# A change to a kernel

A Trainium2 kernel in Tile for eight cores. Each change is traced through the code before it is run; then its result is given, and at the end why.

## The inputs

From the reference program:

~~~python
kernel_name = 'mk_flamingo_gated_d1_seqx_r4_667d55'
~~~

The reference program's inputs, by name, type and shape, before any split over the cores:

~~~text
x: bfloat16 [8, 112, 256]
ctx_1024: bfloat16 [8, 375, 256]
g_xattn: bfloat16 [1]
g_ffn: bfloat16 [1]
L0_xattn_Wq: bfloat16 [256, 256]
L0_xattn_bq: bfloat16 [256]
L0_xattn_Wk: bfloat16 [256, 256]
L0_xattn_bk: bfloat16 [256]
L0_xattn_Wv: bfloat16 [256, 256]
L0_xattn_bv: bfloat16 [256]
L0_xattn_Wo: bfloat16 [256, 256]
L0_xattn_bo: bfloat16 [256]
L0_ffn_gate_w: bfloat16 [256, 8]
L0_ffn_gate_b: bfloat16 [8]
L0_ffn_sw1: bfloat16 [1, 256, 512]
L0_ffn_sb1: bfloat16 [1, 512]
L0_ffn_sw2: bfloat16 [1, 256, 256]
L0_ffn_sb2: bfloat16 [1, 256]
L0_ffn_rw1: bfloat16 [8, 256, 512]
L0_ffn_rb1: bfloat16 [8, 512]
L0_ffn_rw2: bfloat16 [8, 256, 256]
L0_ffn_rb2: bfloat16 [8, 256]
~~~

## The kernel

This version passes the check below.

~~~python
import concourse.bass as bass
import concourse.tile as tile
from concourse import mybir
from concourse.libnrt import PhysicalAddress, get_dma_mask_from_physical, logical_to_physical_core_id
BF = mybir.dt.bfloat16
F32 = mybir.dt.float32
ALU = mybir.AluOpType
ACT = mybir.ActivationFunctionType
AX = mybir.AxisListType
ET = mybir.EngineType
S = 112
D = 256
H = 16
BIG = -1.0e30
def input_shard_spec():
    b = ("core_a", "core_b", "hbm")
    return {"x": (b, None, None), "ctx_1024": (b, None, None)}
def bcast(ap, n, at):
    dims = [list(d) for d in ap.ap]
    dims.insert(at, [0, n])
    return bass.AP(ap.tensor, ap.offset, dims)
def kernel(tc: tile.TileContext, ins: dict, outs: list) -> None:
    nc = tc.nc
    x, ctx, out = ins["x"], ins["ctx_1024"], outs[0]
    W = lambda n: ins["L0_xattn_" + n]
    Fw = lambda n: ins["L0_ffn_" + n]
    with (
        tc.sbuf_pool(name="sb", bufs=1) as sb,
        tc.psum_pool(name="ps", bufs=1) as pp,
    ):
        cnt = [0]
        def ps(bank, shape, dt=F32):
            cnt[0] += 1
            return pp.tile(shape, dt, tag=f"b{bank}", name=f"ps{cnt[0]}")
        def t(shape, dt, name):
            return sb.tile(shape, dt, name=name)
        V, A, P, T = nc.vector, nc.scalar, nc.gpsimd, nc.tensor
        x_sb = t([S, D], BF, "x_sb")
        c_sb = t([S, D], BF, "c_sb")
        wq = t([128, 2, D], BF, "wq")
        wk = t([128, 2, D], BF, "wk")
        wv = t([128, 2, D], BF, "wv")
        wo = t([128, 2, D], BF, "wo")
        rp = t([128, D], BF, "rp")
        bqr = t([128, 128], BF, "bqr")
        bkr = t([128, 128], BF, "bkr")
        gx = t([128, 2], BF, "gx")
        gw = t([128, 2, 8], BF, "gw")
        gb = t([S, 8], BF, "gb")
        b1 = t([128, 512], BF, "b1")
        b2 = t([128, D], BF, "b2")
        w1s = t([128, 2, 512], BF, "w1s")
        w2s = t([128, 2, 256], BF, "w2s")
        w1r = [t([128, 2, 2, 512], BF, f"w1r{i}") for i in range(4)]
        w2r = [t([128, 2, 2, 256], BF, f"w2r{i}") for i in range(4)]
        w1 = lambda e: w1s if e == 8 else w1r[e // 2][:, e % 2]
        w2 = lambda e: w2s if e == 8 else w2r[e // 2][:, e % 2]
        ident = t([128, 128], BF, "ident")
        identf = t([128, 128], F32, "identf")
        mask = t([S, S], BF, "mask")
        lneps = t([S, 1], F32, "lneps")
        va = t([S, H, 17], BF, "va")
        wqT = t([128, 2, 4, 4, 32], BF, "wqT")
        wkT = t([128, 2, 4, 4, 32], BF, "wkT")
        cw = t([S, 128], BF, "cw")
        kpf = lambda a: a.rearrange("(k p) f -> p k f", p=128)
        padrow = lambda r: r[0:4, :].rearrange("g (j d) -> g j d", j=4)[:, :, 0:16]
        row = lambda a: a.rearrange("(o n) -> o n", o=1)
        expert = lambda n, i: Fw(n)[2 * i:2 * i + 2].rearrange("e (k p) f -> p e k f", p=128)
        hot = lambda i, n=S: ident[:, i:i + 1].to_broadcast([128, n])
        with tc.manual_schedule(engines={ET.PE, ET.Activation, ET.DVE, ET.Pool, ET.SP}):
            nc.sync.dma_start(out=x_sb[:], in_=x[0])
            nc.sync.dma_start(out=c_sb[:], in_=ctx[0, :S, :])
            nc.sync.dma_start(out=wk[:], in_=kpf(W("Wk")[:, :]))
            nc.sync.dma_start(out=wq[:], in_=kpf(W("Wq")[:, :]))
            nc.sync.dma_start(out=wv[:], in_=kpf(W("Wv")[:, :]))
            nc.sync.dma_start(out=wo[:], in_=kpf(W("Wo")[:, :]))
            wz = t([128, 128], BF, "wz")
            V.memset(wz[:], 0.0)
            V.memset(ident[:], 1.0)
            V.memset(bkr[:], 0.0)
            V.memset(bqr[:], 0.0)
            V.memset(mask[:], 0.0)
            V.memset(rp[:], 0.0)
            V.memset(lneps[:], 1e-5)
            A.preload_act_table_set("natural_log_exp_and_others")
            for w in (wkT, wqT):
                V.memset(w[:].rearrange("p k g j d -> p (k g j) d")[:, :, 16:32], 0.0)
            V.memset(b1[:], 0.0)
            V.memset(b2[:], 0.0)
            P.affine_select(out=ident[:], in_=ident[:], compare_op=ALU.is_equal, fill=0.0, base=0, pattern=[[-1, 128]], channel_multiplier=1)
            P.affine_select(out=mask[:], in_=mask[:], compare_op=ALU.is_ge, fill=BIG, base=0, pattern=[[-1, S]], channel_multiplier=1)
            P.dma_start(out=padrow(bkr), in_=W("bk")[:].rearrange("(j g d) -> g j d", j=4, g=4))
            P.dma_start(out=padrow(bqr), in_=W("bq")[:].rearrange("(j g d) -> g j d", j=4, g=4))
            P.dma_start(out=rp[0:1, :], in_=row(W("bv")[:]))
            P.dma_start(out=rp[1:2, :], in_=row(W("bo")[:]))
            P.dma_start(out=gx[:, 0:1], in_=ins["g_xattn"][:].partition_broadcast(128))
            P.dma_start(out=gx[:, 1:2], in_=ins["g_ffn"][:].partition_broadcast(128))
            nc.sync.dma_start(out=gw[:], in_=kpf(Fw("gate_w")[:, :]))
            nc.sync.dma_start(out=gb[:], in_=Fw("gate_b")[:].partition_broadcast(S))
            nc.sync.dma_start(out=b1[0:8, :], in_=Fw("rb1")[:, :])
            nc.sync.dma_start(out=b1[8:9, :], in_=Fw("sb1")[:, :])
            nc.sync.dma_start(out=b2[0:8, :], in_=Fw("rb2")[:, :])
            nc.sync.dma_start(out=b2[8:9, :], in_=Fw("sb2")[:, :])
            for i in range(4):
                nc.sync.dma_start(out=w1r[i][:], in_=expert("rw1", i))
            nc.sync.dma_start(out=w1s[:], in_=kpf(Fw("sw1")[0]))
            for i in range(4):
                nc.sync.dma_start(out=w2r[i][:], in_=expert("rw2", i))
            nc.sync.dma_start(out=w2s[:], in_=kpf(Fw("sw2")[0]))
            mone = t([128, 2], F32, "mone")
            P.memset(mone[:], -1.0)
            P.memset(va[:, :, 16:17], 1.0)
            P.memset(cw[:], 0.0)
            P.tensor_copy(out=identf[:], in_=ident[:])
            every = t([S, 8, D], BF, "every")
            P.memset(every[:], 0.0)
            avg = t([128, 128], BF, "avg")
            gbh = t([S, 8], F32, "gbh")
            P.tensor_scalar(out=gbh[:], in0=gb[:], scalar1=0.5, scalar2=None, op0=ALU.mult)
            P.memset(avg[:], 0.5 / D)
            I = ident[:S, :S]
            def dummy(p, src):
                T.matmul(p[:], lhsT=src, rhs=bcast(src[:, 0:S], 4, 1), start=True, stop=True, skip_group_check=True)
            pd = ps(4, [128, 4, S])
            for _ in range(3):
                dummy(pd, wz[:])
            sS = [ps(j, [S, 4, S]) for j in range(4)]
            def masked(j):
                T.matmul(sS[j][:], lhsT=I, rhs=bcast(mask[:], 4, 1), start=True, stop=False, skip_group_check=True)
            masked(0)
            masked(1)
            def tr2(bank, src):
                p = ps(bank, [128, 2, S], BF)
                for k in range(2):
                    T.transpose(p[:, k, :], src[:, k * 128:(k + 1) * 128], I)
                return p
            def wtrans(bank, w, i):
                p = ps(bank, [128, D], BF)
                for o in range(2):
                    T.transpose(p[:, o * 128:(o + 1) * 128], w[:, o, i * 128:(i + 1) * 128], ident[:])
                return p
            def wtcopy(f, wT, i, p):
                f(out=wT[:, i, :, :, 0:16], in_=p[:].rearrange("p (j g d) -> p g j d", j=4, g=4))
            def wtrans2(bank, w):
                p = ps(bank, [128, 2, D], BF)
                for i in range(2):
                    for o in range(2):
                        T.transpose(p[:, i, o * 128:(o + 1) * 128], w[:, o, i * 128:(i + 1) * 128], ident[:])
                return p
            def proj(bank, wT, src, off, gs):
                p = ps(bank, [128, len(gs), S])
                for k in range(2):
                    for n, g in enumerate(gs):
                        T.matmul(p[:, n, :], lhsT=wT[:, k, g].rearrange("p j d -> p (j d)"), rhs=src[:, k, :], start=(k == 0 and n == 0), stop=False, skip_group_check=True)
                for n, g in enumerate(gs):
                    T.matmul(p[:, n, :], lhsT=off[:], rhs=hot(g), start=False, stop=(n == len(gs) - 1), skip_group_check=True)
                return p
            st = t([S, 6], F32, "sta")
            mv = t([S, 2], F32, "mva")
            lv = t([S, 1], F32, "lva")
            rs = t([S, 1], F32, "rsa")
            V.bn_stats(out=st[:], in_=x_sb[:])
            V.bn_aggr(out=mv[:], in_=st[:])
            A.activation(out=lv[:], in_=mv[:, 1:2], func=ACT.Ln, bias=lneps[:])
            A.activation(out=rs[:], in_=lv[:], func=ACT.Exp, scale=-0.5)
            cT = t([128, 2, S], BF, "cT")
            xT = t([128, 2, S], BF, "xT")
            kT = t([128, 4, S], BF, "kT")
            qT = t([128, 4, S], BF, "qT")
            wvT = t([128, 2, D], BF, "wvT")
            woT = t([128, 2, D], BF, "woT")
            xn = t([S, D], BF, "xn")
            tg = t([128, 2], F32, "tg")
            pc = tr2(4, c_sb)
            V.tensor_copy(out=cT[:], in_=pc[:])
            masked(2)
            p0 = wtrans(5, wk, 0)
            p1 = wtrans(6, wk, 1)
            wtcopy(A.copy, wkT, 1, p1)
            V.tensor_scalar(out=xn[:], in0=x_sb[:], scalar1=mv[:, 0:1], scalar2=rs[:], op0=ALU.subtract, op1=ALU.mult)
            wtcopy(V.tensor_copy, wkT, 0, p0)
            p2 = wtrans(7, wq, 0)
            p3 = wtrans(4, wq, 1)
            px = tr2(5, xn)
            V.tensor_copy(out=xT[:], in_=px[:])
            wtcopy(V.tensor_copy, wqT, 0, p2)
            wtcopy(A.copy, wqT, 1, p3)
            pk = proj(6, wkT, cT, bkr, range(4))
            A.copy(out=kT[:], in_=pk[:])
            pwv = wtrans2(7, wv)
            V.tensor_copy(out=wvT[:], in_=pwv[:])
            pq0 = proj(4, wqT, xT, bqr, (0, 1))
            pq1 = proj(5, wqT, xT, bqr, (2, 3))
            V.tensor_copy(out=qT[:, 0:2], in_=pq0[:])
            A.copy(out=qT[:, 2:4], in_=pq1[:])
            pv = ps(7, [S, D])
            for k in range(2):
                T.matmul(pv[:], lhsT=cT[:, k, :], rhs=wvT[:, k, :], start=(k == 0), stop=False)
            T.matmul(pv[:], lhsT=hot(0), rhs=rp[:], start=False, stop=True)
            V.tensor_copy(out=va[:, :, 0:16], in_=pv[:].rearrange("p (h d) -> p h d", d=16))
            masked(3)
            tT = {}
            for g in range(4):
                for j in range(4):
                    r = slice(32 * j, 32 * j + 16)
                    T.matmul(sS[j][:, g, :], lhsT=qT[r, g, :], rhs=kT[r, g, :], start=False, stop=(g == 3), skip_group_check=True)
            for j, b in enumerate((6, 7, 4, 5)):
                tT[j] = ps(b, [S, 4, S])
            for g in range(4):
                for j in range(4):
                    r = slice(32 * j, 32 * j + 16)
                    T.matmul(tT[j][:, g, :], lhsT=kT[r, g, :], rhs=qT[r, g, :], start=(g == 0), stop=False, skip_group_check=True)
            def maskedT(j):
                T.matmul(tT[j][:], lhsT=mask[:], rhs=bcast(I, 4, 1), start=False, stop=False, skip_group_check=True)
            maskedT(0)
            maskedT(1)
            A.activation(out=tg[:], in_=gx[:], func=ACT.Exp, scale=2.0)
            bsel = t([128, S], BF, "bsel")
            P.tensor_scalar(out=tg[:], in0=tg[:], scalar1=1.0, scalar2=None, op0=ALU.add)
            P.tensor_tensor(out=tg[:], in0=tg[:], in1=mone[:], op=ALU.pow)
            P.tensor_scalar(out=tg[:], in0=tg[:], scalar1=-2.0, scalar2=1.0, op0=ALU.mult, op1=ALU.add)
            P.tensor_scalar(out=bsel[:], in0=hot(1), scalar1=tg[:, 0:1], scalar2=None, op0=ALU.mult)
            negm = t([S, 4, 4], BF, "negm")
            def rowmax(j):
                V.tensor_reduce(out=negm[:, j, :], in_=sS[j][:], axis=AX.X, op=ALU.max, negate=True)
            for j in range(4):
                rowmax(j)
            pT = t([S, 4, 4, S], BF, "pT")
            ao = t([S, H, 16], BF, "ao")
            rden = t([S, H, 1], F32, "rden")
            aoT = t([128, 2, S], BF, "aoT")
            def shift(j):
                for g in range(4):
                    T.matmul(tT[j][:, g, :], lhsT=negm[:, j, g:g + 1].to_broadcast([S, S]), rhs=I, start=False, stop=(g == 3), skip_group_check=True)
                A.activation(out=pT[:, j], in_=tT[j][:], func=ACT.Exp, scale=0.25)
            def av(j):
                po = ps(j, [S, 4, 17])
                for g in range(4):
                    T.matmul(po[:, g, :], lhsT=pT[:, j, g, :], rhs=va[:, 4 * j + g, :], start=True, stop=True, skip_group_check=True)
                hs = slice(4 * j, 4 * j + 4)
                V.reciprocal(out=rden[:, hs], in_=po[:, :, 16:17])
                V.scalar_tensor_tensor(out=ao[:, hs], in0=po[:, :, 0:16], scalar=tg[:S, 0:1], in1=rden[:, hs].to_broadcast([S, 4, 16]), op0=ALU.mult, op1=ALU.mult)
            def aot(b, bank, copy):
                p = ps(bank, [128, S], BF)
                T.transpose(p[:], ao[:].rearrange("p h d -> p (h d)")[:, b * 128:(b + 1) * 128], I)
                copy(out=aoT[:, b, :], in_=p[:])
            order = [0, 1, 2, 8, 3, 4, 5, 6, 7]
            banks = [6, 5, 3, 0, 1, 6, 5, 3, 0]
            ph = {}
            def bias(i):
                if i not in ph:
                    ph[i] = ps(banks[i], [128, 4, S])
                for j in range(4):
                    T.matmul(ph[i][:, j, :], lhsT=b1[:, j * 128:(j + 1) * 128], rhs=hot(order[i]), start=(j == 0), stop=False, skip_group_check=True)
            shift(0)
            maskedT(2)
            shift(1)
            maskedT(3)
            av(0)
            shift(2)
            av(1)
            shift(3)
            pwo = wtrans2(6, wo)
            A.copy(out=woT[:], in_=pwo[:])
            av(2)
            pout = [ps(b, [S, D]) for b in (7, 4)]
            def residual(p):
                T.matmul(p[:], lhsT=I, rhs=x_sb[:], start=True, stop=False)
                T.matmul(p[:], lhsT=bsel[:], rhs=rp[:], start=False, stop=False)
            def wout(b):
                for p in pout:
                    T.matmul(p[:], lhsT=aoT[:, b, :], rhs=woT[:, b, :], start=False, stop=(b == 1))
            residual(pout[0])
            av(3)
            residual(pout[1])
            aot(0, 1, A.copy)
            pm = ps(0, [128, 5, 9])
            for k in range(2):
                T.matmul(pm[:, 0, 0:8], lhsT=avg[:], rhs=gw[:, k, :], start=(k == 0), stop=False, skip_group_check=True)
            for j in range(4):
                T.matmul(pm[:, 1 + j, :], lhsT=b1[:, j * 128:(j + 1) * 128], rhs=ident[:, 0:9], start=False, stop=(j == 3), skip_group_check=True)
            gw32 = t([128, 2, 8], F32, "gw32")
            b1T = t([128, 4, 9], F32, "b1T")
            wout(0)
            aot(1, 2, V.tensor_copy)
            bias(0)
            bias(1)
            wout(1)
            dummy(ph[1], ident[:])
            bias(1)
            x1 = t([S, D], F32, "x1")
            st = t([S, 6], F32, "stb")
            mv = t([S, 2], F32, "mvb")
            lv = t([S, 1], F32, "lvb")
            rs = t([S, 1], F32, "rsb")
            A.copy(out=x1[:], in_=pout[1][:])
            V.bn_stats(out=st[:], in_=pout[0][:])
            V.bn_aggr(out=mv[:], in_=st[:])
            A.activation(out=lv[:], in_=mv[:, 1:2], func=ACT.Ln, bias=lneps[:])
            A.activation(out=rs[:], in_=lv[:], func=ACT.Exp, scale=-0.5)
            px1 = ps(2, [128, 2, S])
            for k in range(2):
                T.transpose(px1[:, k, :], x1[:, k * 128:(k + 1) * 128], identf[:S, :S])
            V.scalar_tensor_tensor(out=gw32[:], in0=gw[:], scalar=0.5, in1=bcast(pm[:, 0, 0:8], 2, 1), op0=ALU.mult, op1=ALU.subtract)
            V.tensor_copy(out=b1T[:], in_=pm[:, 1:5, :])
            x1T = t([128, 2, S], F32, "x1T")
            A.copy(out=x1T[:], in_=px1[:])
            A.preload_act_table_set("silu_and_others")
            bias(2)
            yn = t([S, D], BF, "yn")
            V.tensor_scalar(out=yn[:], in0=x1[:], scalar1=mv[:, 0:1], scalar2=rs[:], op0=ALU.subtract, op1=ALU.mult)
            bias(3)
            dummy(ph[3], ident[:])
            bias(3)
            py = tr2(1, yn)
            yT = t([128, 2, S], BF, "yT")
            V.tensor_copy(out=yT[:], in_=py[:])
            z = ps(2, [S, 8])
            for k in range(2):
                T.matmul(z[:], lhsT=x1T[:, k, :], rhs=gw32[:, k, :], start=(k == 0), stop=(k == 1))
            lg = t([S, 8], F32, "lg")
            V.scalar_tensor_tensor(out=lg[:], in0=z[:], scalar=rs[:], in1=gbh[:], op0=ALU.mult, op1=ALU.add)
            pf = [pout[0][:, 0:128], pout[1][:, 128:256]]
            hs = {}
            COLS = (4, 5, 6, 7, 8)
            def mm1(i):
                e = order[i]
                fresh = i in COLS
                if fresh:
                    ph[i] = ps(banks[i], [128, 4, S])
                elif i not in ph:
                    bias(i)
                for j in range(4):
                    for k in range(2):
                        T.matmul(ph[i][:, j, :], lhsT=w1(e)[:, k, j * 128:(j + 1) * 128], rhs=yT[:, k, :], start=(fresh and j == 0 and k == 0), stop=(j == 3 and k == 1), skip_group_check=True)
            def silu(i):
                hs[i] = t([128, 2, S], BF, f"sl{i}")
                if i in COLS:
                    for j in range(2):
                        A.activation(out=hs[i][:, j, :], in_=ph[i][:, j, :], func=ACT.Silu, bias=b1T[:, j, order[i]:order[i] + 1])
                else:
                    A.activation(out=hs[i][:], in_=ph[i][:, 0:2, :], func=ACT.Silu)
            def hmul(i):
                h = t([128, 2, S], BF, f"h{i}")
                if i in COLS:
                    for j in range(2):
                        V.scalar_tensor_tensor(out=h[:, j, :], in0=ph[i][:, 2 + j, :], scalar=b1T[:, 2 + j, order[i]:order[i] + 1], in1=hs[i][:, j, :], op0=ALU.add, op1=ALU.mult)
                elif order[i] == 8:
                    V.scalar_tensor_tensor(out=h[:], in0=ph[i][:, 2:4, :], scalar=tg[:, 1:2], in1=hs[i][:], op0=ALU.mult, op1=ALU.mult)
                else:
                    V.tensor_tensor(out=h[:], in0=ph[i][:, 2:4, :], in1=hs[i][:], op=ALU.mult)
                hs[i] = h
            cwb = t([128, 8, S], BF, "cwb")
            cwT = t([128, S], BF, "cwT")
            def wmul(i, eng=None):
                h2 = t([128, 2, S], BF, f"hw{i}")
                (eng or V).tensor_tensor(out=h2[:], in0=hs[i][:], in1=bcast(cwb[:, order[i], :], 2, 1), op=ALU.mult)
                hs[i] = h2
            def cwB(q, bank):
                p = ps(bank, [128, 4, S])
                for e in range(4):
                    T.matmul(p[:, e, :], lhsT=cw[:, 4 * q + e:4 * q + e + 1].to_broadcast([S, 128]), rhs=I, start=True, stop=True, skip_group_check=True)
                A.copy(out=cwb[:, 4 * q:4 * q + 4, :], in_=p[:])
            def mm2(i, last=False):
                for k in range(2):
                    for n in range(2):
                        T.matmul(pf[n], lhsT=hs[i][:, k, :], rhs=w2(order[i])[:, k, n * 128:(n + 1) * 128], start=False, stop=(last and k == 1), skip_group_check=True)
            mx = t([S, 8], F32, "mx")
            V.max(out=mx[:], in_=lg[:])
            th = t([S, 8], F32, "th")
            mm1(0)
            A.activation(out=th[:], in_=lg[:], func=ACT.Tanh, scale=-1.0, bias=mx[:, 0:1])
            silu(0)
            sel = t([S, 8], F32, "sel")
            V.tensor_scalar(out=sel[:], in0=lg[:], scalar1=mx[:, 1:2], scalar2=tg[:S, 1:2], op0=ALU.is_ge, op1=ALU.mult)
            V.tensor_copy(out=cw[:, 8:9], in_=tg[:S, 1:2])
            dn = t([S, 8], F32, "dn")
            V.tensor_scalar(out=dn[:], in0=th[:], scalar1=1.0, scalar2=None, op0=ALU.add)
            nu = t([S, 8], F32, "nu")
            V.tensor_scalar(out=nu[:], in0=th[:], scalar1=-1.0, scalar2=1.0, op0=ALU.mult, op1=ALU.add)
            V.reciprocal(out=dn[:], in_=dn[:])
            ex = t([S, 8], F32, "ex")
            zs = t([S, 1], F32, "zs")
            V.scalar_tensor_tensor(out=ex[:], in0=nu[:], scalar=1.0, in1=dn[:], op0=ALU.mult, op1=ALU.mult, accum_out=zs[:])
            V.reciprocal(out=zs[:], in_=zs[:])
            V.scalar_tensor_tensor(out=cw[:, 0:8], in0=ex[:], scalar=zs[:], in1=sel[:], op0=ALU.mult, op1=ALU.mult)
            mm1(1)
            silu(1)
            mm1(2)
            silu(2)
            mm1(3)
            silu(3)
            mm1(4)
            silu(4)
            hmul(0)
            cwB(0, 2)
            hmul(1)
            pct = ps(6, [128, S], BF)
            T.transpose(pct[:], cw[:], I)
            V.tensor_copy(out=cwT[:], in_=pct[:])
            mm1(5)
            silu(5)
            cwB(1, 2)
            hmul(2)
            wmul(0)
            hmul(3)
            wmul(1, P)
            hmul(4)
            mm1(6)
            silu(6)
            for n in range(2):
                c = slice(n * 128, n * 128 + 128)
                T.matmul(pf[n], lhsT=cwT[:], rhs=b2[:, c], start=False, stop=False, skip_group_check=True)
            wmul(2)
            hmul(5)
            mm1(7)
            silu(7)
            wmul(4, P)
            hmul(6)
            mm1(8)
            silu(8)
            wmul(5, P)
            wmul(6, P)
            hmul(7)
            wmul(7)
            hmul(8)
            wmul(8)
            for i in (0, 3, 1, 2, 4, 5, 6, 7):
                mm2(i)
            mm2(8, True)
            mine = t([S, D], BF, "mine")
            V.tensor_copy(out=mine[:, 0:128], in_=pf[0])
            A.copy(out=mine[:, 128:256], in_=pf[1])
        def route(arm):
            rank, node = arm.logical % 8, arm.node_id_4
            to = logical_to_physical_core_id(arm.logical - rank, node, trn_type="TRN2")
            return rank, PhysicalAddress.from_phys(to), get_dma_mask_from_physical(int(arm) % 128, to)
        with tc.collective(replica_groups=[list(range(8))], shared_outs=[every[:]], sems=1) as cc:
            (recv,) = cc.sems
            for arm in tc.SwitchCoreId([ET.Pool], n=256):
                rank, to, engines = route(arm)
                if rank:
                    cc.remote_dma(every[:, rank, :], mine[:], remote_sem=recv, pid=to.pnc, routing_id=to.rid, dma_engine_mask=engines)
                else:
                    base, node = arm.logical, arm.node_id_4
                    senders = [logical_to_physical_core_id(base + r, node, trn_type="TRN2") for r in range(1, 8)]
                    arrivals = sum(bin(get_dma_mask_from_physical(p, int(arm) % 128)).count("1") for p in senders)
                    cc.wait_entry_barrier(synchronizes=[every[:]])
                    cc.wait_inc(recv, arrivals, acquire=[every[:]])
        nc.sync.dma_start(out=out[0], in_=mine[:])
        nc.sync.dma_start(out=out[1:8].rearrange("b t f -> t b f"), in_=every[:, 1:8, :])
~~~

## The check

Each version is built for the chip and then run in the instruction-level simulator with its race detector on. The run must end, and the outputs must be finite and agree with the reference within bounds. A version can fail by a data race, a semaphore race, a deadlock, NaN or inf, wrong values, a read of memory that it has not written, or a refusal by the build. The simulator fills memory that was never written with NaN and refuses most reads of bytes that still belong to an earlier tile. Tile gives a tile its slot at its first write; tiles of one tag take their slots in the order in which the code first writes them, while other ready work may be reordered; a deadlock over slots is found when the kernel is built.

## Change 1, to the kernel above

~~~diff
--- before.py
+++ after.py
@@ -42,8 +42,7 @@
         wv = t([128, 2, D], BF, "wv")
         wo = t([128, 2, D], BF, "wo")
         rp = t([128, D], BF, "rp")
-        bqr = t([128, 128], BF, "bqr")
-        bkr = t([128, 128], BF, "bkr")
+        bqk = t([128, 2, 2], BF, "bqk")
         gx = t([128, 2], BF, "gx")
         gw = t([128, 2, 8], BF, "gw")
         gb = t([S, 8], BF, "gb")
@@ -60,11 +59,10 @@
         mask = t([S, S], BF, "mask")
         lneps = t([S, 1], F32, "lneps")
         va = t([S, H, 17], BF, "va")
-        wqT = t([128, 2, 4, 4, 32], BF, "wqT")
-        wkT = t([128, 2, 4, 4, 32], BF, "wkT")
+        wqT = t([128, 2, D], BF, "wqT")
+        wkT = t([128, 2, D], BF, "wkT")
         cw = t([S, 128], BF, "cw")
         kpf = lambda a: a.rearrange("(k p) f -> p k f", p=128)
-        padrow = lambda r: r[0:4, :].rearrange("g (j d) -> g j d", j=4)[:, :, 0:16]
         row = lambda a: a.rearrange("(o n) -> o n", o=1)
         expert = lambda n, i: Fw(n)[2 * i:2 * i + 2].rearrange("e (k p) f -> p e k f", p=128)
         hot = lambda i, n=S: ident[:, i:i + 1].to_broadcast([128, n])
@@ -78,20 +76,16 @@
             wz = t([128, 128], BF, "wz")
             V.memset(wz[:], 0.0)
             V.memset(ident[:], 1.0)
-            V.memset(bkr[:], 0.0)
-            V.memset(bqr[:], 0.0)
             V.memset(mask[:], 0.0)
             V.memset(rp[:], 0.0)
             V.memset(lneps[:], 1e-5)
             A.preload_act_table_set("natural_log_exp_and_others")
-            for w in (wkT, wqT):
-                V.memset(w[:].rearrange("p k g j d -> p (k g j) d")[:, :, 16:32], 0.0)
             V.memset(b1[:], 0.0)
             V.memset(b2[:], 0.0)
             P.affine_select(out=ident[:], in_=ident[:], compare_op=ALU.is_equal, fill=0.0, base=0, pattern=[[-1, 128]], channel_multiplier=1)
             P.affine_select(out=mask[:], in_=mask[:], compare_op=ALU.is_ge, fill=BIG, base=0, pattern=[[-1, S]], channel_multiplier=1)
-            P.dma_start(out=padrow(bkr), in_=W("bk")[:].rearrange("(j g d) -> g j d", j=4, g=4))
-            P.dma_start(out=padrow(bqr), in_=W("bq")[:].rearrange("(j g d) -> g j d", j=4, g=4))
+            P.dma_start(out=bqk[:, 0, :], in_=W("bk")[:].rearrange("(g p) -> p g", p=128))
+            P.dma_start(out=bqk[:, 1, :], in_=W("bq")[:].rearrange("(g p) -> p g", p=128))
             P.dma_start(out=rp[0:1, :], in_=row(W("bv")[:]))
             P.dma_start(out=rp[1:2, :], in_=row(W("bo")[:]))
             P.dma_start(out=gx[:, 0:1], in_=ins["g_xattn"][:].partition_broadcast(128))
@@ -123,13 +117,13 @@
             def dummy(p, src):
                 T.matmul(p[:], lhsT=src, rhs=bcast(src[:, 0:S], 4, 1), start=True, stop=True, skip_group_check=True)
             pd = ps(4, [128, 4, S])
-            for _ in range(3):
+            for _ in range(2):
                 dummy(pd, wz[:])
             sS = [ps(j, [S, 4, S]) for j in range(4)]
             def masked(j):
                 T.matmul(sS[j][:], lhsT=I, rhs=bcast(mask[:], 4, 1), start=True, stop=False, skip_group_check=True)
-            masked(0)
-            masked(1)
+            for j in range(3):
+                masked(j)
             def tr2(bank, src):
                 p = ps(bank, [128, 2, S], BF)
                 for k in range(2):
@@ -141,20 +135,17 @@
                     T.transpose(p[:, o * 128:(o + 1) * 128], w[:, o, i * 128:(i + 1) * 128], ident[:])
                 return p
             def wtcopy(f, wT, i, p):
-                f(out=wT[:, i, :, :, 0:16], in_=p[:].rearrange("p (j g d) -> p g j d", j=4, g=4))
+                f(out=wT[:, i], in_=p)
             def wtrans2(bank, w):
                 p = ps(bank, [128, 2, D], BF)
                 for i in range(2):
                     for o in range(2):
                         T.transpose(p[:, i, o * 128:(o + 1) * 128], w[:, o, i * 128:(i + 1) * 128], ident[:])
                 return p
-            def proj(bank, wT, src, off, gs):
-                p = ps(bank, [128, len(gs), S])
+            def proj(bank, wT, src, g):
+                p = ps(bank, [128, S])
                 for k in range(2):
-                    for n, g in enumerate(gs):
-                        T.matmul(p[:, n, :], lhsT=wT[:, k, g].rearrange("p j d -> p (j d)"), rhs=src[:, k, :], start=(k == 0 and n == 0), stop=False, skip_group_check=True)
-                for n, g in enumerate(gs):
-                    T.matmul(p[:, n, :], lhsT=off[:], rhs=hot(g), start=False, stop=(n == len(gs) - 1), skip_group_check=True)
+                    T.matmul(p[:], lhsT=wT[:, k, g * 128:(g + 1) * 128], rhs=src[:, k, :], start=(k == 0), stop=(k == 1))
                 return p
             st = t([S, 6], F32, "sta")
             mv = t([S, 2], F32, "mva")
@@ -166,55 +157,73 @@
             A.activation(out=rs[:], in_=lv[:], func=ACT.Exp, scale=-0.5)
             cT = t([128, 2, S], BF, "cT")
             xT = t([128, 2, S], BF, "xT")
-            kT = t([128, 4, S], BF, "kT")
-            qT = t([128, 4, S], BF, "qT")
+            kM = t([128, 2, 2, S], BF, "kM")
+            qT = t([128, 2, S], BF, "qT")
+            half = t([128, 2], F32, "half")
+            bqkf = t([128, 2, 2], F32, "bqkf")
+            bkm = t([128, 2, 2], F32, "bkm")
+            V.tensor_reduce(out=half[:], in_=ident[:].rearrange("p (j v d) -> p v j d", j=4, v=2), axis=AX.XY, op=ALU.add)
             wvT = t([128, 2, D], BF, "wvT")
             woT = t([128, 2, D], BF, "woT")
             xn = t([S, D], BF, "xn")
             tg = t([128, 2], F32, "tg")
             pc = tr2(4, c_sb)
             V.tensor_copy(out=cT[:], in_=pc[:])
-            masked(2)
+            masked(3)
             p0 = wtrans(5, wk, 0)
             p1 = wtrans(6, wk, 1)
-            wtcopy(A.copy, wkT, 1, p1)
+            wtcopy(A.copy, wkT, 1, p1[:])
             V.tensor_scalar(out=xn[:], in0=x_sb[:], scalar1=mv[:, 0:1], scalar2=rs[:], op0=ALU.subtract, op1=ALU.mult)
-            wtcopy(V.tensor_copy, wkT, 0, p0)
-            p2 = wtrans(7, wq, 0)
-            p3 = wtrans(4, wq, 1)
-            px = tr2(5, xn)
+            wtcopy(V.tensor_copy, wkT, 0, p0[:])
+            V.tensor_copy(out=bqkf[:], in_=bqk[:])
+            V.tensor_tensor(out=bkm[:], in0=bcast(bqkf[:, 0, :], 2, 1), in1=bcast(half[:], 2, 2), op=ALU.mult)
+            pwq = wtrans2(7, wq)
+            px = tr2(4, xn)
+            pk = [proj(5 + g, wkT, cT, g) for g in range(2)]
+            wtcopy(A.copy, wqT, 1, pwq[:, 1])
             V.tensor_copy(out=xT[:], in_=px[:])
-            wtcopy(V.tensor_copy, wqT, 0, p2)
-            wtcopy(A.copy, wqT, 1, p3)
-            pk = proj(6, wkT, cT, bkr, range(4))
-            A.copy(out=kT[:], in_=pk[:])
-            pwv = wtrans2(7, wv)
-            V.tensor_copy(out=wvT[:], in_=pwv[:])
-            pq0 = proj(4, wqT, xT, bqr, (0, 1))
-            pq1 = proj(5, wqT, xT, bqr, (2, 3))
-            V.tensor_copy(out=qT[:, 0:2], in_=pq0[:])
-            A.copy(out=qT[:, 2:4], in_=pq1[:])
-            pv = ps(7, [S, D])
+            wtcopy(V.tensor_copy, wqT, 0, pwq[:, 0])
+            for v in range(2):
+                A.activation(out=kM[:, v, 1, :], in_=pk[1][:], func=ACT.Identity, scale=half[:, v:v + 1], bias=bkm[:, v, 1:2])
+                V.tensor_scalar(out=kM[:, v, 0, :], in0=pk[0][:], scalar1=bqkf[:, 0, 0:1], scalar2=half[:, v:v + 1], op0=ALU.add, op1=ALU.mult)
+            pwv = wtrans2(5, wv)
+            pq0 = proj(4, wqT, xT, 0)
+            pq1 = proj(7, wqT, xT, 1)
+            V.tensor_scalar(out=qT[:, 0], in0=pq0[:], scalar1=bqkf[:, 1, 0:1], scalar2=None, op0=ALU.add)
+            A.activation(out=qT[:, 1], in_=pq1[:], func=ACT.Identity, bias=bqkf[:, 1, 1:2])
+            A.copy(out=wvT[:], in_=pwv[:])
+            tT = {}
+            def sT(j, bank):
+                tT[j] = ps(bank, [S, 4, S])
+            def sMM(p, start, lhs, rhs, jg):
+                j, g, v = jg
+                r = slice(32 * j, 32 * j + 32)
+                ops = {"q": qT[r, g, :], "k": kM[r, v, g, :]}
+                T.matmul(p[2 * g + j // 2][:, 2 * (j % 2) + v, :], lhsT=ops[lhs], rhs=ops[rhs], start=start, stop=False, skip_group_check=True)
+            def maskedT(j):
+                T.matmul(tT[j][:], lhsT=mask[:], rhs=bcast(I, 4, 1), start=False, stop=False, skip_group_check=True)
+            for f in range(2):
+                for v in range(2):
+                    for j in range(4):
+                        sMM(sS, False, "q", "k", (j, j % 2 ^ f, v))
+            sT(0, 4)
+            sT(1, 7)
+            for v in range(2):
+                for f in range(2):
+                    for b in range(2):
+                        sMM(tT, v == 0 and f == 0, "k", "q", (2 * b + f, 0, v))
+            maskedT(0)
+            maskedT(1)
+            pv = ps(6, [S, D])
             for k in range(2):
                 T.matmul(pv[:], lhsT=cT[:, k, :], rhs=wvT[:, k, :], start=(k == 0), stop=False)
             T.matmul(pv[:], lhsT=hot(0), rhs=rp[:], start=False, stop=True)
-            V.tensor_copy(out=va[:, :, 0:16], in_=pv[:].rearrange("p (h d) -> p h d", d=16))
-            masked(3)
-            tT = {}
-            for g in range(4):
-                for j in range(4):
-                    r = slice(32 * j, 32 * j + 16)
-                    T.matmul(sS[j][:, g, :], lhsT=qT[r, g, :], rhs=kT[r, g, :], start=False, stop=(g == 3), skip_group_check=True)
-            for j, b in enumerate((6, 7, 4, 5)):
-                tT[j] = ps(b, [S, 4, S])
-            for g in range(4):
-                for j in range(4):
-                    r = slice(32 * j, 32 * j + 16)
-                    T.matmul(tT[j][:, g, :], lhsT=kT[r, g, :], rhs=qT[r, g, :], start=(g == 0), stop=False, skip_group_check=True)
-            def maskedT(j):
-                T.matmul(tT[j][:], lhsT=mask[:], rhs=bcast(I, 4, 1), start=False, stop=False, skip_group_check=True)
-            maskedT(0)
-            maskedT(1)
+            A.copy(out=va[:, :, 0:16], in_=pv[:].rearrange("p (h d) -> p h d", d=16))
+            sT(2, 5)
+            for v in range(2):
+                for f in range(2):
+                    sMM(tT, v == 0 and f == 0, "k", "q", (f, 1, v))
+            maskedT(2)
             A.activation(out=tg[:], in_=gx[:], func=ACT.Exp, scale=2.0)
             bsel = t([128, S], BF, "bsel")
             P.tensor_scalar(out=tg[:], in0=tg[:], scalar1=1.0, scalar2=None, op0=ALU.add)
@@ -254,15 +263,18 @@
                 for j in range(4):
                     T.matmul(ph[i][:, j, :], lhsT=b1[:, j * 128:(j + 1) * 128], rhs=hot(order[i]), start=(j == 0), stop=False, skip_group_check=True)
             shift(0)
-            maskedT(2)
+            sT(3, 6)
+            for v in range(2):
+                for f in range(2):
+                    sMM(tT, v == 0 and f == 0, "k", "q", (2 + f, 1, v))
+            maskedT(3)
             shift(1)
-            maskedT(3)
+            shift(2)
             av(0)
-            shift(2)
+            pwo = wtrans2(4, wo)
+            V.tensor_copy(out=woT[:], in_=pwo[:])
+            shift(3)
             av(1)
-            shift(3)
-            pwo = wtrans2(6, wo)
-            A.copy(out=woT[:], in_=pwo[:])
             av(2)
             pout = [ps(b, [S, D]) for b in (7, 4)]
             def residual(p):
@@ -272,23 +284,24 @@
                 for p in pout:
                     T.matmul(p[:], lhsT=aoT[:, b, :], rhs=woT[:, b, :], start=False, stop=(b == 1))
             residual(pout[0])
+            residual(pout[1])
             av(3)
-            residual(pout[1])
             aot(0, 1, A.copy)
+            gw32 = t([128, 2, 8], F32, "gw32")
+            b1T = t([128, 4, 9], F32, "b1T")
+            bias(1)
+            wout(0)
+            aot(1, 2, V.tensor_copy)
+            bias(2)
+            wout(1)
             pm = ps(0, [128, 5, 9])
             for k in range(2):
                 T.matmul(pm[:, 0, 0:8], lhsT=avg[:], rhs=gw[:, k, :], start=(k == 0), stop=False, skip_group_check=True)
             for j in range(4):
                 T.matmul(pm[:, 1 + j, :], lhsT=b1[:, j * 128:(j + 1) * 128], rhs=ident[:, 0:9], start=False, stop=(j == 3), skip_group_check=True)
-            gw32 = t([128, 2, 8], F32, "gw32")
-            b1T = t([128, 4, 9], F32, "b1T")
-            wout(0)
-            aot(1, 2, V.tensor_copy)
-            bias(0)
-            bias(1)
-            wout(1)
             dummy(ph[1], ident[:])
             bias(1)
+            bias(0)
             x1 = t([S, D], F32, "x1")
             st = t([S, 6], F32, "stb")
             mv = t([S, 2], F32, "mvb")
@@ -323,7 +336,7 @@
             V.scalar_tensor_tensor(out=lg[:], in0=z[:], scalar=rs[:], in1=gbh[:], op0=ALU.mult, op1=ALU.add)
             pf = [pout[0][:, 0:128], pout[1][:, 128:256]]
             hs = {}
-            COLS = (4, 5, 6, 7, 8)
+            COLS = (4, 5, 6, 7)
             def mm1(i):
                 e = order[i]
                 fresh = i in COLS
@@ -391,27 +404,27 @@
             silu(2)
             mm1(3)
             silu(3)
+            hmul(0)
+            cwB(0, 1)
+            pct = ps(2, [128, S], BF)
+            T.transpose(pct[:], cw[:], I)
+            V.tensor_copy(out=cwT[:], in_=pct[:])
+            hmul(1)
             mm1(4)
             silu(4)
-            hmul(0)
-            cwB(0, 2)
-            hmul(1)
-            pct = ps(6, [128, S], BF)
-            T.transpose(pct[:], cw[:], I)
-            V.tensor_copy(out=cwT[:], in_=pct[:])
-            mm1(5)
-            silu(5)
             cwB(1, 2)
             hmul(2)
             wmul(0)
             hmul(3)
+            mm1(5)
+            silu(5)
+            for n in range(2):
+                c = slice(n * 128, n * 128 + 128)
+                T.matmul(pf[n], lhsT=cwT[:], rhs=b2[:, c], start=False, stop=False, skip_group_check=True)
             wmul(1, P)
             hmul(4)
             mm1(6)
             silu(6)
-            for n in range(2):
-                c = slice(n * 128, n * 128 + 128)
-                T.matmul(pf[n], lhsT=cwT[:], rhs=b2[:, c], start=False, stop=False, skip_group_check=True)
             wmul(2)
             hmul(5)
             mm1(7)
~~~

### Trace

1. Hunks in order.
   - `bqr`, `bkr` become `bqk [128,2,2]`.
   - `wqT`, `wkT` lose their padding.
   - The bias DMAs are reshaped, and two memsets plus the pad memset go.
   - There are two dummies instead of three; `masked(0..2)` run early and `masked(3)` later.
   - `wtcopy` and `proj` are rewritten.
   - `kM`, `half`, `bqkf`, `bkm` are new. Scores go through `sMM` into banks 0–3, and `tT` into banks 4, 7, 5, 6.
   - `pv` moves to bank 6 and `pwo` to bank 4.
   - `pm`, `bias` and `residual` are reordered.
   - `COLS` loses 8, `cwB(0)` moves to bank 1, `pct` to bank 2, and the `b2` matmuls move earlier.

2. Are removed names still read? `bkr`, `bqr` and `padrow` occurred only in the memsets, the DMAs and `proj`, all replaced. `bqk[:, 0, :]` and `bqk[:, 1, :]` are filled over 128 partitions by two DMAs, so every element that `bqkf` copies is written. The DRAM side steps 128 elements in its last dim; the Trainium skill states this lowers to one descriptor per element, 256 per DMA, which is slow but legal.

3. Is `half` right? `"p (j v d) -> p v j d"` with j=4, v=2 gives d=16. Row p of `ident` has its one at column p, so `half[p,v]` is 1 when (p//16)%2 equals v. Then `bkm[p,v,g] = bk[g]*half[v]`, shaped [128,2,2] on both inputs. The activation gives half·k + half·bk, and the `tensor_scalar` gives (k+bk)·half; they agree. The scale and bias pointers are fp32 [128,1], which both engines take.

4. Do heads land where `av` expects them? `proj` yields feature 128g+p, so the head is 8g + 2j + v for p = 32j+16v+d. `sMM` writes `p[2g + j//2]`, slot `2*(j%2)+v`.
   - First: j=0, g=0, v=0 gives tile 0, slot 0, head 0.
   - Middle: j=3, g=0, v=1 gives tile 1, slot 3, head 7.
   - Last: j=3, g=1, v=1 gives tile 3, slot 3, head 15.
   In each case 4·tile+slot is the head, matching `va[:, 4 * j + g, :]`. The masked half of `kM` removes the sibling head in the 32-row contraction. Values hold.

5. Are the accumulation bits sound? `masked(j)` starts each `sS` bank over its full width; the 16 `sMM` calls add. For `tT`, `v == 0 and f == 0` starts each bank once: (0,0,0) on tile 0, (2,0,0) on tile 1, (0,1,0) on tile 2, (2,1,0) on tile 3. Slots not yet written have clear bits and are overwritten. `sS` has no `stop` any more; the Trainium skill says `last_mm` has no observable effect, and the calls carry `skip_group_check=True`. No wrong sum arises in program order.

6. Slot order, bank by bank.
   - Bank 4: `pd`, `pc`, `px`, `pq0`, `tT[0]`, `pwo`, `pout[1]`.
   - Bank 5: `p0`, `pk[0]`, `pwv`, `tT[2]`, `ph[1]`, `ph[6]`.
   - Bank 6: `p1`, `pk[1]`, `pv`, `tT[3]`, `ph[0]`, `ph[5]`.
   - Bank 7: `pwq`, `pq1`, `tT[1]`, `pout[0]`.
   Each predecessor's last reader stands earlier in the text: for instance `V.tensor_copy(out=woT[:], in_=pwo[:])` precedes `residual(pout[1])`, and the A copy of `pv` precedes `sT(3, 6)`. No cycle.

7. Banks 0–3 late: `po` 0–3, then `aot` on 1 and 2, `ph[2]` on 3, `pm` on 0, `px1` on 2, `ph[3]` on 0, `py` on 1, `z` on 2. `cwB(0, 1)` follows the `yT` copy, `pct` on 2 follows `lg`, `mm1(4)` on 1 follows the `cwb` copy. `mm1(5)` needs `hmul(0)`, `mm1(6)` needs `hmul(1)`, `mm1(7)` needs `hmul(2)`, and `mm1(8)` needs `hmul(3)`; all are earlier. These close.

8. Index 8 outside `COLS`: `mm1(8)` finds `i not in ph`, runs `bias(8)` on bank 0 with `hot(7)`, and accumulates. `silu(8)` then uses no bias, and `hmul(8)` takes the plain product. `bias(2)` runs twice, but its j=0 start clears the bank, so the bias is not doubled. `cwb` entries 0–3 precede `wmul(0..2)` and `wmul(4, P)`; entries 4–7 precede the rest. `cwT` is copied before the moved `b2` matmuls.

9. Which array rows write which bank at once? The new slice is `r = slice(32 * j, 32 * j + 32)`, so j is the row tile. Before, `sS[j]` and `tT[j]` each received quadrant j only. Now tile `2 * g + j // 2` receives two values of j. The `sS` sweep with f=0 runs j=0,1,2,3 onto banks 0, 2, 1, 3; with f=1 onto 2, 0, 3, 1. Bank 2 gets row tile 32 at the end of f=0, then row tile 0 three matmuls later.

10. The `tT` sweeps are tighter. Tiles 0 and 1: j=0 (bank 4), j=2 (bank 7), j=1 (bank 4), j=3 (bank 7). Tile 2: `(f, 1, v)` gives j=0 then j=1 back to back, both into bank 5 on output partitions 0–111; v=1 repeats it. Tile 3 does the same with j=2 and j=3 on bank 6. Each streams 112 fp32 columns.

11. Does queue order settle that? The Trainium skill's TensorE page has matmuls of different row groups running concurrently, about 4 ns apart, so the second is writing while the first still is. Its PSUM page says different row tiles cannot access one bank together, that software must synchronise them, and that error 1004 follows at four or more columns. Disjoint slots do not help, since the rule is per bank and quadrant. No instruction of another kind stands between the pair, and none waits: both operands, `kM` and `qT`, were ready from the `sS` sweep. Tile gives two TensorE writes queue order only. The suspicion stands.

12. Weighing. Arithmetic, slots, written bytes and operand rules all hold. The remaining fault is the pair of row tiles 0 and 32 writing bank 5 adjacently, and bank 6 with 64 and 96; the earlier `sS` and `tT[0]` sweeps are exposed as well. It would be met as a PSUM bank conflict before any value is compared. Whether the detector models overlap of two PE row tiles is not shown in the printed lines, so a pass stays possible. The forecast is a bank conflict.

Verdict before the run: it fails with a data race (chance of passing: 42 in 100).

### Result

The version failed with a data race.

~~~text
concourse.bass_interp.WorkerRaceCondition: Worker process crashed during simulation: 1 (exit code 1), 2 (exit code 1), 3 (exit code 1), 4 (exit code 1), 5 (exit code 1), 6 (exit code 1), 7 (exit code 1), 8 (exit code 1)
Worker 1 raised bass_rust.PsumBankConflict: PSUM bank conflict (core 0): PE WRITE(ps4_190) and the earlier PE WRITE(ps4_190) both use PSUM bank 3, partitions 0-31, and nothing orders them: the earlier instruction is PE instruction #72 and engine PE is only synchronized with PE instructions through #60. PSUM collision: two Tensor Engine matmuls from different row tiles (stationary operands at SBUF partitions 32 and 0, tiling mode 32x128) write the same PSUM bank quadrant (partitions 0-111 and 0-111) without ordering. The PE array runs different row tiles of one tiling mode concurrently; on trn2 [cut]
Prior Instruction I-271 :  PE Matmult out=[dt.float32@ps4_190_set+336:[[448, 112], [1, 112]]] in=[dt.bfloat16@kM_205_set+14672:[[448, 32], [1, 112]], dt.bfloat16@qT_206_set+7280:[[224, 32], [1, 112]]] start_tensor_calc=False stop_tensor_calc=False tile_size=(32, 128) tile_position=(32, 0) ldweights=False  layer=timed_kernel
Current Instruction I-274 :  PE Matmult out=[dt.float32@ps4_190_set:[[448, 112], [1, 112]]] in=[dt.bfloat16@kM_205_set+112:[[448, 32], [1, 112]], dt.bfloat16@qT_206_set+112:[[224, 32], [1, 112]]] start_tensor_calc=False stop_tensor_calc=False tile_size=(32, 128) tile_position=(0, 0) ldweights=False  layer=timed_kernel
Prior Instruction Traceback:
File "kernel.py", line 208, in kernel
sMM(sS, False, "q", "k", (j, j % 2 ^ f, v))
File "kernel.py", line 202, in sMM
T.matmul(p[2 * g + j // 2][:, 2 * (j % 2) + v, :], lhsT=ops[lhs], rhs=ops[rhs], start=start, stop=False, skip_group_check=True)
~~~

## Trying a fix

Steps 9 to 11 found this. I-271 is (j, g, v) = (1, 1, 1), row tile 32, and I-274 is (0, 1, 0), row tile 0; both write `sS[2]`, the message's ps4. Indexing score tiles by j, in `sS` and `tT` alike, gives each bank one row tile.

~~~diff
--- before.py
+++ after.py
@@ -200,5 +200,5 @@
                 r = slice(32 * j, 32 * j + 32)
                 ops = {"q": qT[r, g, :], "k": kM[r, v, g, :]}
-                T.matmul(p[2 * g + j // 2][:, 2 * (j % 2) + v, :], lhsT=ops[lhs], rhs=ops[rhs], start=start, stop=False, skip_group_check=True)
+                T.matmul(p[j][:, 2 * g + v, :], lhsT=ops[lhs], rhs=ops[rhs], start=start, stop=False, skip_group_check=True)
             def maskedT(j):
                 T.matmul(tT[j][:], lhsT=mask[:], rhs=bcast(I, 4, 1), start=False, stop=False, skip_group_check=True)
@@ -212,5 +212,5 @@
                 for f in range(2):
                     for b in range(2):
-                        sMM(tT, v == 0 and f == 0, "k", "q", (2 * b + f, 0, v))
+                        sMM(tT, v == 0 and f == 0, "k", "q", (b, f, v))
             maskedT(0)
             maskedT(1)
@@ -223,5 +223,5 @@
             for v in range(2):
                 for f in range(2):
-                    sMM(tT, v == 0 and f == 0, "k", "q", (f, 1, v))
+                    sMM(tT, v == 0 and f == 0, "k", "q", (2, f, v))
             maskedT(2)
             A.activation(out=tg[:], in_=gx[:], func=ACT.Exp, scale=2.0)
@@ -247,8 +247,9 @@
                 po = ps(j, [S, 4, 17])
                 for g in range(4):
-                    T.matmul(po[:, g, :], lhsT=pT[:, j, g, :], rhs=va[:, 4 * j + g, :], start=True, stop=True, skip_group_check=True)
+                    T.matmul(po[:, g, :], lhsT=pT[:, j, g, :], rhs=va[:, 8 * (g // 2) + 2 * j + g % 2, :], start=True, stop=True, skip_group_check=True)
                 hs = slice(4 * j, 4 * j + 4)
                 V.reciprocal(out=rden[:, hs], in_=po[:, :, 16:17])
-                V.scalar_tensor_tensor(out=ao[:, hs], in0=po[:, :, 0:16], scalar=tg[:S, 0:1], in1=rden[:, hs].to_broadcast([S, 4, 16]), op0=ALU.mult, op1=ALU.mult)
+                for c in range(2):
+                    V.scalar_tensor_tensor(out=ao[:, 8 * c + 2 * j:8 * c + 2 * j + 2], in0=po[:, 2 * c:2 * c + 2, 0:16], scalar=tg[:S, 0:1], in1=rden[:, 4 * j + 2 * c:4 * j + 2 * c + 2].to_broadcast([S, 2, 16]), op0=ALU.mult, op1=ALU.mult)
             def aot(b, bank, copy):
                 p = ps(bank, [128, S], BF)
@@ -267,5 +268,5 @@
             for v in range(2):
                 for f in range(2):
-                    sMM(tT, v == 0 and f == 0, "k", "q", (2 + f, 1, v))
+                    sMM(tT, v == 0 and f == 0, "k", "q", (3, f, v))
             maskedT(3)
             shift(1)
~~~

Each of the eight score tiles now takes row tile j alone, as before the change. Slot 2g+v holds head 8g+2j+v, which `va` and `ao` now follow, and each `tT` bank still starts once. `ao` is complete after `av(3)`, before either `aot`. The new risks are a head mix-up and a later fault that the first one hid; the slot order is untouched, so a pass is likely. Chance of passing: 85 in 100.

The patched version passed the check.

The pass confirms the remapping of scores, `va` and `ao` as a whole; no run tested the `tT` hunks alone, and the patched version was not run on a chip. It cures the fault: each score bank takes one row tile between full-array matmuls, with no wait added. It gives up the pairing of two row tiles in the sweeps of `tT[2]` and `tT[3]`, and splits the `ao` write in each `av` in two.

## Why change 1 failed

The deciding rule is in the Trainium skill's PSUM page: different row tiles may not write one bank at once, and software must order them. Before the change, the score matmuls contracted 16 rows inside row tile j and wrote only `sS[j]` or `tT[j]`, which protected these lines.

A chip would be harmed: the Trainium skill measured error 1004 on such writes from 4 columns up, and these have 112. This kernel was not run on one; the clearest overlap is likely the back-to-back j=0, j=1 pair on `tT[2]`.

The trace in hindsight. The forecast was right. Steps 9 and 11 decided it, and both hold: step 9 recounts the bank sequence and step 11 names the rule.

Step 12 put its weight on "row tiles 0 and 32 writing bank 5 adjacently" and listed the `sS` sweep as merely exposed as well; the sweep runs earlier and is what was reported.

The failing run settles step 12's open doubt: the detector does model row tiles, and queue order alone does not satisfy it. The `tT` pairs of step 10 are the same fault, not reached in that run; the patched version gives each `tT[j]` row tile j alone, and it passed.

To carry over. When a change remaps which PSUM tile a row-tiled matmul writes, list the row tile (start partition of the operands) against the bank for the whole sweep. Writes from two row tiles of one tiling mode into one bank and quadrant need an ordering beyond the TensorE queue, even on disjoint columns and several matmuls apart.
